# A change to a kernel

A Trainium2 kernel in raw Bass. Each change is traced through the code before it is run; then its result is given, and at the end why.

## The inputs

The reference program's inputs, by name, type and shape:

~~~text
x: float32 [4096, 128]
adj: float32 [4096, 4096]
L0_gnn_h0: float32 [4096, 128]
L0_gnn_a: float32 [256, 1]
L0_gnn_temp: float32 [5]
L1_gnn_weight: float32 [128, 128]
L1_gnn_bias: float32 [128]
L2_gnn_gcn_w: float32 [128, 128]
L2_gnn_gcn_b: float32 [128]
L2_gnn_ln_g: float32 [128]
L2_gnn_ln_b: float32 [128]
L2_gnn_w_in: float32 [128, 512]
L2_gnn_conv_w: float32 [256, 4]
L2_gnn_conv_b: float32 [256]
L2_gnn_w_xp: float32 [256, 40]
L2_gnn_w_dt: float32 [8, 256]
L2_gnn_b_dt: float32 [256]
L2_gnn_A_log: float32 [256, 16]
L2_gnn_D_skip: float32 [256]
L2_gnn_w_out: float32 [256, 128]
L3_gnn_W: float32 [128, 128]
L3_gnn_B: float32 [128]
~~~

## The kernel

This version passes the check below. Parts that the changes do not touch are left out, as marked.

~~~python
from contextlib import ExitStack
import concourse.bass as bass
from concourse import mybir
ALU = mybir.AluOpType
ACT = mybir.ActivationFunctionType
AX_X = mybir.AxisListType.X
F32, BF16, F16 = mybir.dt.float32, mybir.dt.bfloat16, mybir.dt.float16
F8, U8, I32 = mybir.dt.float8e4, mybir.dt.uint8, mybir.dt.int32
RMAX = bass.bass_isa.ReduceOp.max
P = 128
N = 4096
D = 128
NT = N // P
BANK = 512
COLS = D + 3
ALPHA = 0.2
THRESH = 1e-6
EPS = 1e-5
SUMSCALE = 16384.0
HALFMAX = 30000.0
ROWNORM = 11.32
SPREAD = 14.0
DI = 256
NH = DI // P
DS = 16
DTR = 8
KC = 4
T = 1024
NCH = N // T
TB = T // BANK
TPC = T // P
class Chain:
    def __init__(self, eng, sem):
        self.eng, self.sem, self.start, self.per = eng, sem, 0, None
    def begin(self, idx=0, per=None):
        self.idx, self.k = idx, 0
        self.per = self.per if per is None else per
    def __call__(self, ins):
        self.k += 1
        ins.then_inc(self.sem, 1)
        at = self.start + self.k
        if self.per is not None:
            at = at + self.idx * self.per
        self.eng.wait_ge(self.sem, at)
    def end(self):
        if self.per is None:
            self.per = self.k
        assert self.per == self.k
    def close(self, n=1):
        self.start += n * self.per
        self.per = None
def build(nc, A, out):
    ctx = ExitStack()
    with ctx:
        ctx.enter_context(nc.allow_non_contiguous_dma(reason="a few small vectors go to one element a partition"))
        sb = lambda n, s, d: ctx.enter_context(nc.sbuf_tensor(n, s, d))
        sem = lambda n: ctx.enter_context(nc.semaphore(n))
# ... lines 58 to 96 left out
        EE = sb("EE", [P, 2, NT], F32)
# ... lines 98 to 109 left out
        sc = sb("sc", [P, 48], F32)
        stat = sb("stat", [P, 4], F32)
        red = sb("red", [P, 4], F32)
        ta = sb("ta", [P, 2, 2 * COLS], F32)
# ... lines 114 to 121 left out
        xn = sb("xn", [P, 2, D], F32)
        x3t = sb("x3t", [P, D], F32)
        flag = sb("flag", [P, 1], I32)
        W3, b3row = ones, a2rep
        outt = xn
        cwrow = s1r[:, 0, 0:2 * DI * KC].bitcast(F32)
        dbcs = mT[0:DTR + 2 * DS, 0, :].bitcast(F32)
        PS = ctx.enter_context(nc.psum_tensor("PS", [P, 8, BANK], F32))
        stS = nc.dram_tensor("scratch_s1T", [NT, P, N], U8).ap()
        stM = nc.dram_tensor("scratch_mT", [NT, P, N], U8).ap()
        f2d = nc.dram_tensor("scratch_f2", [1, N], F32).ap()
        bcd = nc.dram_tensor("scratch_bc", [2 * DS, N], F32).ap()
# ... lines 134 to 138 left out
        S = {n: sem(n) for n in (
            "pad", "s_f2d", "s_flag", "s_x", "s_w", "s_id", "s_tr0", "s_xT", "s_f", "s_fc", "s_col", "s_red", "s_ex", "s_exd", "s_y0", "s_y0a", "s_init",
            "v_chain", "a_chain", "g_chain", "p_w",
            "adj0", "adj1", "a_s1", "a_adjT", "a_adjE", "a_s1Tp", "a_s1E", "a_s2", "a_prod", "a_ta", "a_tail", "a_feat", "a_low", "a_spl", "a_stS0", "a_stS1", "a_stM0", "a_stM1",
# ... lines 143 to 146 left out
            "m_dA", "m_dBu", "m_h", "m_st", "m_hC", "m_y", "m_yg", "m_yo", "m_o", "m_var", "m_std", "m_x3", "m_out0", "m_out1", "m_s0")}
        S.update({"g_" + n: sem("g_" + n) for n in ("bar", "in", "adj", "ask", "did", "rows", "tr", "trE", "prod", "end",
                                                    "hx", "hT", "hE", "px", "pT", "pE", "py", "pd", "fin", "var", "std", "out")})
        def passed(eng):
            eng.sem_inc(S["pad"], 1)
# ... lines 152 to 160 left out
        PER = NH * DS
        def chunks(eng, chunk, c0):
            chunk(c0, 0)
            with eng.Fori(1, NCH) as a:
                chunk(a + c0 if c0 else a, a)
        def bank2(b):
            return PS[:, b:b + TB, :].rearrange("p b n -> p (b n)")
        def mamba_sync(q, c0):
            def chunk(c, a):
# ... lines 170 to 187 left out
                for t in range(TPC):
                    q.wait_ge(S["m_x3"], c * TPC + t + 1)
                    passed(q)
                    q.dma_start(out_rows[bass.ds(a * TPC + t, 1)].rearrange("o p d -> (o p) d"), outt[:, t % 2, :]).then_inc(S[f"m_out{t % 2}"], 16)
            chunks(q, chunk, c0)
        def mamba_pe(p, c0):
            p.wait_ge(S["m_s0"], 4 if c0 else 2)
            def chunk(c, a):
                p.wait_ge(S["m_o"], c * TPC)
                for h in range(NH):
                    for b in range(TB):
                        for k in range(KC):
                            ins = p.matmul(PS[:, TB * h + b, :], wtap[:, k, h * P:(h + 1) * P], h2T[:, bass.ds(a * T + (b * BANK + k), BANK)], start=(k == 0), stop=(k == KC - 1))
                    ins.then_inc(S["m_x"], 1)
                for h in range(NH):
                    for b in range(TB):
                        ins = p.matmul(PS[:, 4 + TB * h + b, :], win[:, DI + h * P:DI + (h + 1) * P], h2T[:, bass.ds(a * T + (b * BANK + KC - 1), BANK)], start=True, stop=True)
                    ins.then_inc(S["m_z"], 1)
                p.wait_ge(S["m_u"], c * NH + NH)
                for b in range(TB):
                    for h in range(NH):
                        ins = p.matmul(PS[0:DTR + 2 * DS, b, :], wxp[:, h, :], u[:, h, b * BANK:(b + 1) * BANK], start=(h == 0), stop=(h == NH - 1))
                ins.then_inc(S["m_dbc"], 1)
                p.wait_ge(S["m_dbcE"], c + 1)
                p.wait_ge(S["m_sz"], c * NH + NH)
                for h in range(NH):
                    for b in range(TB):
                        ins = p.matmul(PS[:, 4 + TB * h + b, :], wdt[:, h * P:(h + 1) * P], dbcs[0:DTR, b * BANK:(b + 1) * BANK], start=True, stop=True)
                    ins.then_inc(S["m_dt"], 1)
                for i in range(PER):
                    h = i % NH
                    p.wait_ge(S["m_hC"], c * PER + i + 1)
                    for b in range(TB):
                        ins = p.matmul(PS[:, TB * h + b, :], idf[:], hC[:, i % 2, b * BANK:(b + 1) * BANK], start=(i < NH), stop=(i >= PER - NH))
                    ins.then_inc(S["m_y"], 1)
                p.wait_ge(S["m_yg"], c * NH + NH)
                p.wait_ge(S["m_sp"], c * NH + NH)
                for t in range(TPC):
                    bank = 4 + t % 4
                    if t >= 4:
                        p.wait_ge(S["m_o"], c * TPC + t - 3)
                    for h in range(NH):
                        ins = p.matmul(PS[:, bank, 0:D], dtu[:, h, t * P:(t + 1) * P], wout[:, h, :], start=(h == 0), stop=(h == NH - 1))
                    ins.then_inc(S["m_yo"], 1)
            chunks(p, chunk, c0)
# ... lines 233 to 273 left out
            def chunk(c, a):
                g.wait_ge(S["m_dtu"], c * NH + NH)
                for i in range(PER):
                    n, h = i // NH, i % NH
                    if h == 0:
                        g.wait_ge(S[f"m_B{n % 2}"], c * (8 * DS) + 16 * (n // 2 + 1))
                    if i < 2:
                        g.wait_ge(S["m_h"], c * PER)
                    else:
                        g.wait_ge(S["m_h"], c * PER + i - 1)
                    g.tensor_tensor(dBu[:, i % 2, :], dtu[:, h, :], Br[:, n % 2, :], ALU.mult).then_inc(S["m_dBu"], 1)
            chunks(g, chunk, c0)
        def mamba_vector(v, ct, norm, c0):
            def chunk(c, a):
                ct.begin(a, 4 * NH + (7 if c0 else 6) * TPC)
                for h in range(NH):
                    v.wait_ge(S["m_sp"], c * NH + h + 1)
                    ct(v.scalar_tensor_tensor(out=dt[:, h, :], in0=sp[:, 0, :], scalar=1.0, in1=sp2[:, 0, :], op0=ALU.subtract, op1=ALU.subtract))
                    ct(v.tensor_tensor(dt[:, h, :], sp[:, 1, :], dt[:, h, :], ALU.subtract))
                    ct(v.tensor_tensor(dt[:, h, :], dt[:, h, :], sp2[:, 1, :], ALU.add))
                    v.tensor_tensor(dtu[:, h, :], dt[:, h, :], u[:, h, :], ALU.mult).then_inc(S["m_dtu"], 1)
                def readout(i):
                    n, h = i // NH, i % NH
                    if h == 0:
                        v.wait_ge(S[f"m_C{n % 2}"], c * (8 * DS) + 16 * (n // 2 + 1))
                    if i < 2:
                        v.wait_ge(S["m_y"], c * PER)
                    else:
                        v.wait_ge(S["m_y"], c * PER + i - 1)
                    v.wait_ge(S["m_h"], c * PER + i + 1)
                    v.tensor_tensor(hC[:, i % 2, :], hh[:, i % 2, :], Cr[:, n % 2, :], ALU.mult).then_inc(S["m_hC"], 1)
                    v.tensor_copy(state[:, i:i + 1], hh[:, i % 2, T - 1:T]).then_inc(S["m_st"], 1)
                for i in range(PER):
                    v.wait_ge(S["m_dA"], c * PER + i + 1)
                    v.wait_ge(S["m_dBu"], c * PER + i + 1)
                    v.wait_ge(S["m_st"], c * PER + (i - 1 if i >= 2 else 0))
                    v.tensor_tensor_scan(hh[:, i % 2, :], dA[:, i % 2, :], dBu[:, i % 2, :], state[:, i:i + 1], ALU.mult, ALU.add).then_inc(S["m_h"], 1)
                    if i:
                        readout(i - 1)
                readout(PER - 1)
                v.wait_ge(S["m_y"], c * PER + PER)
                v.wait_ge(S["m_st"], c * PER + PER)
                for h in range(NH):
                    ct(v.scalar_tensor_tensor(out=u[:, h, :], in0=u[:, h, :], scalar=dskip[:, h:h + 1], in1=bank2(TB * h), op0=ALU.mult, op1=ALU.add))
                    v.tensor_tensor(dtu[:, h, :], u[:, h, :], sz[:, h, :], ALU.mult).then_inc(S["m_yg"], 1)
                for t in range(TPC):
                    r = xs[:, bass.ds(a * TPC + t, 1), :].rearrange("p o d -> p (o d)")
                    v.wait_ge(S["m_yo"], c * TPC + t + 1)
                    ct(v.tensor_tensor(tb[:, 0:D], PS[:, 4 + t % 4, 0:D], r, ALU.add))
                    v.sem_inc(S["m_o"], 1)
                    ct(norm("m", tb[:, 0:D], x3t[:], 0, c * 2 * TPC + 2 * t + 1))
                    if c0:
                        passed(v)
                        ct(v.tensor_copy(r, x3t[:]))
                    if t >= 2:
                        v.wait_ge(S[f"m_out{t % 2}"], c * 64 + 16 * (t // 2))
                    else:
                        v.wait_ge(S[f"m_out{t % 2}"], c * 64)
                    norm("m", x3t[:], outt[:, t % 2, :], 1, c * 2 * TPC + 2 * t + 2).then_inc(S["m_x3"], 1)
                    v.wait_ge(S["m_x3"], c * TPC + t + 1)
                ct.end()
            chunks(v, chunk, c0)
            ct.close(NCH)
        A0, A1 = adjt[:, 0, :], adjt[:, 1, :]
        GT = s1r[:, :, :].rearrange("p a n -> p (a n)").bitcast(F32)
        KEYS1, KEYS2, CONV, GCN, DIST = range(5)
        ASKS = [2, 2, 1, 1, 3]
        RHS = [xs, feat, feat, feat, feat]
        STEPS = [17, 14, 7, 6, 6]
        NEG = -9000000000000000.0
        def if_general(eng, body):
            eng.wait_ge(S["s_flag"], 1)
            r = eng.value_load(flag[0:1, 0:1])
            with eng.If(r > 0):
                eng.drain().then_inc(S["g_bar"], 1)
                eng.wait_ge(S["g_bar"], 5)
                body(eng)
        def general_sync(q):
            q.dma_start(xs[:, :, :], A["x"].rearrange("(t p) d -> p t d", p=P)).then_inc(S["g_in"], 16)
            q.dma_start(f2row[:, 0:N], f2d[0].partition_broadcast(P)).then_inc(S["g_in"], 16)
            q.dma_start(W3[:], A["L3_gnn_W"]).then_inc(S["g_in"], 16)
            q.dma_start(b3row[:], A["L3_gnn_B"].partition_broadcast(P)).then_inc(S["g_in"], 16)
            for m in range(5):
                if m == DIST:
                    mamba_sync(q, NCH)
                    for par in range(2):
                        q.wait_ge(S[f"m_out{par}"], 16 * NT)
                with q.Fori(0, NT) as it:
                    q.wait_ge(S["g_end"], it + (1 + m * NT))
                    passed(q)
                    if m == KEYS2:
                        q.dma_start(h0t[:, 0, :], h0_rows[bass.ds(it, 1)].rearrange("o p d -> (o p) d")).then_inc(S["g_adj"], 16)
                    q.dma_start(A0, adj_rows[bass.ds(it, 1)].rearrange("o p n -> (o p) n")).then_inc(S["g_adj"], 16)
                    if m == DIST:
                        q.wait_ge(S["g_fin"], it + 2)
                        passed(q)
                        q.dma_start(out_rows[bass.ds(it, 1)].rearrange("o p d -> (o p) d"), outt[:, 0, :]).then_inc(S["g_out"], 16)
            q.wait_ge(S["g_out"], 16 * NT)
        def general_pe(p):
            def product(m):
                with p.Fori(0, NT) as it:
                    p.wait_ge(S["g_rows"], it + (1 + m * NT))
                    for g in range(8):
                        if g >= 2:
                            p.wait_ge(S["g_trE"], it * 8 + (8 * m * NT + g - 1))
                        for k in range(4):
                            j = 4 * g + k
                            src = A0 if m in (CONV, GCN) else A1
                            ins = p.transpose(PS[:, 4 + g % 2, k * P:(k + 1) * P], src[:, j * P:(j + 1) * P], idf[:])
                        ins.then_inc(S["g_tr"], 1)
                    p.wait_ge(S["g_trE"], it * 8 + (8 * m * NT + 8))
                    for j in range(NT):
                        ins = p.matmul(PS[:, 0, 0:D], GT[:, j * P:(j + 1) * P], RHS[m][:, j, :], start=(j == 0), stop=(j == NT - 1))
                    ins.then_inc(S["g_prod"], 1)
                    if m == GCN:
                        p.wait_ge(S["g_hx"], it + 1)
                        p.transpose(PS[:, 6, 0:P], xn[:, 0, :], idf[:]).then_inc(S["g_hT"], 1)
            def project(k, W):
                with p.Fori(0, NT) as t:
                    p.wait_ge(S["g_px"], t + (1 + k * NT))
                    p.transpose(PS[:, 4, 0:P], xn[:, 0, :], idf[:]).then_inc(S["g_pT"], 1)
                    p.wait_ge(S["g_pE"], t + (1 + k * NT))
                    p.matmul(PS[:, 5, 0:D], xTt[:, 0, :], W[:], start=True, stop=True).then_inc(S["g_py"], 1)
            product(KEYS1)
            product(KEYS2)
            project(0, W1)
            product(CONV)
            project(1, Wg)
            product(GCN)
            mamba_pe(p, NCH)
            project(2, W3)
            product(DIST)
        def general_scalar(s, ch):
            def product(m):
                with s.Fori(0, NT) as it:
                    asks = [sum(ASKS[:m]) * NT]
                    def asked():
                        asks[0] += 1
                        s.wait_ge(S["g_ask"], it * ASKS[m] + asks[0])
                    if m in (KEYS1, KEYS2):
                        asked()
                        s.activation(A1, A1, ACT.Exp, bias=tc[:, 1:2], accum_out=tc[:, 2:3]).then_inc(S["g_did"], 1)
                    if m == KEYS1:
                        asked()
                        s.activation(A0, A1, ACT.Square, accum_out=tc[:, 3:4]).then_inc(S["g_did"], 1)
                    if m == DIST:
                        asked()
                        s.activation(A1, A1, ACT.Square, bias=tc[:, 1:2]).then_inc(S["g_did"], 1)
                        asked()
                        s.activation(A1, A1, ACT.Exp, scale=-2.0).then_inc(S["g_did"], 1)
                    for g in range(8):
                        s.wait_ge(S["g_tr"], it * 8 + (8 * m * NT + g + 1))
                        s.activation(GT[:, g * BANK:(g + 1) * BANK], PS[:, 4 + g % 2, :], ACT.Copy).then_inc(S["g_trE"], 1)
                    if m != KEYS1:
                        asked()
                        s.activation(rstd[:, 0:1], mv[:, 1:2], ACT.Sqrt, bias=sc[:, 12:13]).then_inc(S["g_did"], 1)
                    if m == GCN:
                        s.wait_ge(S["g_hT"], it + 1)
                        s.activation(h2T[:, bass.ds(it * P + 3, P)], PS[:, 6, 0:P], ACT.Identity, scale=lng[:, 0:1], bias=lnb[:, 0:1]).then_inc(S["g_hE"], 1)
            def project(k):
                with s.Fori(0, NT) as t:
                    s.wait_ge(S["g_pT"], t + (1 + k * NT))
                    s.activation(xTt[:, 0, :], PS[:, 4, 0:P], ACT.Copy).then_inc(S["g_pE"], 1)
            product(KEYS1)
            product(KEYS2)
            s.wait_ge(S["g_fin"], 1)
            s.activation(dsc[:], dinv[:], ACT.Sqrt).then_inc(S["g_std"], 1)
            project(0)
            product(CONV)
            project(1)
            product(GCN)
            mamba_scalar(s, ch, NCH)
            project(2)
            product(DIST)
        def general_gpsimd(g):
            mamba_gpsimd(g, NCH)
        def general_vector(v, ct, norm):
            row = lambda ap, t: ap[:, bass.ds(t, 1), :].rearrange("p o d -> p (o d)")
            z = tb[:, 0:D]
            def product(m):
                asks = [0]
                with v.Fori(0, NT) as it:
                    one = lambda ap: ap[:, bass.ds(it, 1)]
                    base = sum(ASKS[:m]) * NT
                    ct.begin(it, STEPS[m])
                    def ask(ins):
                        asks[0] += 1
                        ins.then_inc(S["g_ask"], 1)
                        v.wait_ge(S["g_did"], it * ASKS[m] + (base + asks[0]))
                    loads = 2 if m == KEYS2 else 1
                    v.wait_ge(S["g_adj"], it * (16 * loads) + 16 * (loads + (m + (m > KEYS2)) * NT))
                    if m in (KEYS1, KEYS2):
                        if m == KEYS1:
                            ct(v.tensor_reduce(tc[:, 4:5], A0, AX_X, ALU.add))
                            passed(v)
                            ct(v.tensor_copy(one(deg), tc[:, 4:5]))
                        ct(v.tensor_scalar(A1, f2row[:, 0:N], f12[:, bass.ds(it, 1), 0], None, ALU.add))
                        ct(v.scalar_tensor_tensor(out=A1, in0=A1, scalar=ALPHA, in1=A1, op0=ALU.mult, op1=ALU.max))
                        ct(v.tensor_scalar(A0, A0, 0.0, NEG, ALU.is_le, ALU.mult))
                        ct(v.tensor_tensor(A1, A1, A0, ALU.add))
                        ct(v.tensor_reduce(tc[:, 0:1], A1, AX_X, ALU.max))
                        ask(v.tensor_scalar(tc[:, 1:2], tc[:, 0:1], -1.0, None, ALU.mult))
                        if m == KEYS1:
                            ask(v.tensor_copy(tc[:, 0:1], tc[:, 2:3]))
                        v.sem_inc(S["g_rows"], 1)
                    elif m == DIST:
                        ct(v.memset(tc[:, 1:2], -1.0))
                        ask(v.reciprocal(A1, A0))
                        ask(v.tensor_copy(tc[:, 0:1], tc[:, 1:2]))
                        ct(v.scalar_tensor_tensor(out=A1, in0=A0, scalar=1.0, in1=A1, op0=ALU.is_lt, op1=ALU.mult))
                        v.sem_inc(S["g_rows"], 1)
                    else:
                        ct(v.memset(tc[:, 1:2], -1.0))
                        v.sem_inc(S["g_rows"], 1)
                    v.wait_ge(S["g_prod"], it + (1 + m * NT))
                    num = PS[:, 0, 0:D]
                    if m == KEYS1:
                        ct(v.reciprocal(tc[:, 4:5], tc[:, 2:3]))
                        passed(v)
                        ct(v.tensor_copy(one(rden), tc[:, 4:5]))
                        ct(v.tensor_scalar(tc[:, 5:6], tc[:, 3:4], tc[:, 4:5], 0.5, ALU.mult, ALU.mult))
                        ct(v.tensor_scalar(tc[:, 5:6], tc[:, 5:6], tc[:, 4:5], None, ALU.mult))
                        passed(v)
                        ct(v.tensor_copy(one(rsum), tc[:, 5:6]))
                        ct(v.tensor_tensor(tc[:, 6:7], sc[:, 22:23], tc[:, 5:6], ALU.subtract))
                        ct(v.tensor_scalar(z, row(xs, it), tc[:, 6:7], None, ALU.mult))
                        ct(v.scalar_tensor_tensor(out=z, in0=num, scalar=tc[:, 4:5], in1=z, op0=ALU.mult, op1=ALU.add))
                        ct(v.tensor_scalar(tb[:, D:2 * D], z, -THRESH, THRESH, ALU.max, ALU.min))
                        ct(v.tensor_tensor(row(feat, it), z, tb[:, D:2 * D], ALU.subtract))
                    elif m == KEYS2:
                        ct(v.reciprocal(tc[:, 4:5], tc[:, 2:3]))
                        ct(v.tensor_scalar(z, num, tc[:, 4:5], None, ALU.mult))
                        ct(v.scalar_tensor_tensor(out=tb[:, D:2 * D], in0=z, scalar=sc[:, 27:28], in1=row(feat, it), op0=ALU.mult, op1=ALU.add))
                        ct(v.scalar_tensor_tensor(out=z, in0=z, scalar=coe[:, 1:2], in1=row(xs, it), op0=ALU.mult, op1=ALU.add))
                        ct(v.scalar_tensor_tensor(out=z, in0=tb[:, D:2 * D], scalar=one(k2), in1=z, op0=ALU.mult, op1=ALU.add))
                        ct(v.scalar_tensor_tensor(out=z, in0=h0t[:, 0, :], scalar=sc[:, 26:27], in1=z, op0=ALU.mult, op1=ALU.add))
                    elif m == CONV:
                        ct(v.tensor_tensor(z, num, row(feat, it), ALU.add))
                        ct(v.scalar_tensor_tensor(out=z, in0=z, scalar=one(dinv), in1=row(xs, it), op0=ALU.mult, op1=ALU.add))
                        ct(v.tensor_tensor(z, z, b1row[:], ALU.add))
                    elif m == GCN:
                        ct(v.tensor_tensor(z, num, bgrow[:], ALU.add))
                        ct(v.tensor_scalar(z, z, 0.0, None, ALU.max))
                    else:
                        ct(v.tensor_tensor(z, num, row(xs, it), ALU.add))
                    if m != KEYS1:
                        ct(v.bn_stats(bn6[:], z))
                        passed(v)
                        ask(v.bn_aggr(mv[:], bn6[:]))
                        ct(v.reciprocal(rstd[:, 0:1], rstd[:, 0:1]))
                        dst = xn[:, 0, :] if m in (GCN, DIST) else row(xs, it)
                        ct(v.tensor_scalar(dst, z, mv[:, 0:1], rstd[:, 0:1], ALU.subtract, ALU.mult))
                    if m == GCN:
                        v.sem_inc(S["g_hx"], 1)
                        v.wait_ge(S["g_hE"], it + 1)
                    if m == DIST:
                        v.sem_inc(S["g_fin"], 1)
                        v.wait_ge(S["g_out"], it * 16 + 16)
                    passed(v)
                    v.sem_inc(S["g_end"], 1)
                    ct.end()
                ct.close(NT)
            def project(k, scale, bias):
                with v.Fori(0, NT) as t:
                    ct.begin(t, 2)
                    passed(v)
                    ct(v.tensor_copy(xn[:, 0, :], row(xs, t)))
                    v.sem_inc(S["g_px"], 1)
                    v.wait_ge(S["g_py"], t + (1 + k * NT))
                    if scale is not None:
                        ct(v.tensor_scalar(row(feat, t), PS[:, 5, 0:D], scale[:, bass.ds(t, 1)], None, ALU.mult))
                    elif bias is not None:
                        ct(v.tensor_tensor(row(feat, t), PS[:, 5, 0:D], bias, ALU.add))
                    else:
                        passed(v)
                        ct(v.tensor_copy(row(feat, t), PS[:, 5, 0:D]))
                    ct.end()
                ct.close(NT)
            v.wait_ge(S["g_in"], 64)
            v.sem_inc(S["g_end"], 1)
            product(KEYS1)
            ct.begin()
            ct(v.tensor_scalar(k2[:], rsum[:], coe[:, 1:2], sc[:, 25:26], ALU.mult, ALU.add))
            ct.end(); ct.close()
            product(KEYS2)
            ct.begin()
            v.tensor_scalar(dinv[:], deg[:], 1.0, None, ALU.add).then_inc(S["g_fin"], 1)
            v.wait_ge(S["g_std"], 1)
            ct(v.reciprocal(dinv[:], dsc[:]))
            ct.end(); ct.close()
            project(0, dinv, None)
            product(CONV)
            project(1, None, None)
            v.memset(h2T[:, 0:3], 0.0).then_inc(S["m_s0"], 1)
            v.memset(state[:], 0.0).then_inc(S["m_s0"], 1)
            product(GCN)
            mamba_vector(v, ct, norm, NCH)
            project(2, None, b3row[:])
            product(DIST)
        block = ctx.enter_context(nc.Block())
        def tiles(eng, step, n=NT, lag=0):
            head = 4 if lag else 2
            for it in range(head):
                step(it, it % 2, it)
            with eng.Fori(head // 2, n // 2) as i:
                step(i * 2, 0, None)
                step(i * 2 + 1, 1, None)
            for it in range(n, n + lag):
                step(it, it % 2, it)
        @block.sync
        def _(q):
            q.dma_start(xs[:, :, :], A["x"].rearrange("(t p) d -> p t d", p=P)).then_inc(S["s_x"], 16)
            q.dma_start(acol[:], A["L0_gnn_a"].rearrange("(k d) o -> d (k o)", k=2)).then_inc(S["s_x"], 16)
            q.dma_start(adjt[:, 0, :], adj_rows[0]).then_inc(S["adj0"], 16)
            q.dma_start(adjt[:, 1, :], adj_rows[1]).then_inc(S["adj1"], 16)
            n_w = 0
            for dst, src in (
                (coe[:], A["L0_gnn_temp"].partition_broadcast(P)),
                (W1[:], A["L1_gnn_weight"]), (Wg[:], A["L2_gnn_gcn_w"]),
                (b1row[:], A["L1_gnn_bias"].partition_broadcast(P)),
                (bgrow[:], A["L2_gnn_gcn_b"].partition_broadcast(P)),
                (lng[:], A["L2_gnn_ln_g"].rearrange("(p o) -> p o", o=1)),
                (lnb[:], A["L2_gnn_ln_b"].rearrange("(p o) -> p o", o=1)),
                (win[:], A["L2_gnn_w_in"]),
                (cwrow, A["L2_gnn_conv_w"].rearrange("e k -> (e k)").partition_broadcast(P)),
                (convb[:], A["L2_gnn_conv_b"].rearrange("(h p) -> p h", p=P)),
                (wxp[:], A["L2_gnn_w_xp"].rearrange("(h p) n -> p h n", p=P)),
                (wdt[:], A["L2_gnn_w_dt"]),
                (bdt[:], A["L2_gnn_b_dt"].rearrange("(h p) -> p h", p=P)),
                (Aneg[:], A["L2_gnn_A_log"].rearrange("(h p) n -> p h n", p=P)),
                (dskip[:], A["L2_gnn_D_skip"].rearrange("(h p) -> p h", p=P)),
                (wout[:], A["L2_gnn_w_out"].rearrange("(h p) n -> p h n", p=P)),
            ):
                q.dma_start(dst, src).then_inc(S["s_w"], 16)
                n_w += 1
            q.wait_ge(S["s_fc"], 8)
            q.dma_start(f2d, f2row[0:1, 0:N]).then_inc(S["s_f2d"], 16)
            def step(it, par, static):
                q.wait_ge(S["a_s1E"], 4 * (it + 1))
                passed(q)
                q.dma_start(stS[bass.ds(it, 1)].rearrange("o p n -> (o p) n"), s1T[:, par, :].bitcast(U8)).then_inc(S[f"a_stS{par}"], 16)
                q.dma_start(stM[bass.ds(it, 1)].rearrange("o p n -> (o p) n"), mT[:, par, :].bitcast(U8)).then_inc(S[f"a_stM{par}"], 16)
                if static is None or static < NT - 2:
                    q.wait_ge(S["a_s1"], it + 1)
                    passed(q)
                    q.dma_start(adjt[:, par, :], adj_rows[bass.ds(it + 2, 1)].rearrange("o p n -> (o p) n")).then_inc(S[f"adj{par}"], 16)
            step(0, 0, 0)
            step(1, 1, 1)
            with q.Fori(1, NT // 2 - 1) as i:
                step(i * 2, 0, None)
                step(i * 2 + 1, 1, None)
            step(NT - 2, 0, NT - 2)
            step(NT - 1, 1, NT - 1)
            for par in range(2):
                q.wait_ge(S[f"a_stS{par}"], 16 * NT // 2)
                q.wait_ge(S[f"a_stM{par}"], 16 * NT // 2)
            def step(it, par, static):
                if static == 0:
                    q.wait_ge(S["a_prod"], NT)
                    q.wait_ge(S["a_s2"], NT)
                elif static == 1:
                    pass
                else:
# ... lines 637 to 646 left out
                def step(it, par, static):
                    if static == 0:
                        q.wait_ge(S[prev + "_prod"], NT)
                    elif static != 1:
                        q.wait_ge(S[st + "_prod"], it - 1)
                    passed(q)
                    q.dma_start(mT[:, par, :].bitcast(U8), stM[bass.ds(it, 1)].rearrange("o p n -> (o p) n")).then_inc(S[f"{st}_ldM{par}"], 16)
                tiles(q, step)
            mamba_sync(q, 0)
            for par in range(2):
                q.wait_ge(S[f"m_out{par}"], 16 * NT // 2)
            q.wait_ge(S["s_f2d"], 16)
            if_general(q, general_sync)
# ... lines 660 to 733 left out
            def project(st, W, t, par):
                p.wait_ge(S[st + "_x1" if st == "b" else st + "_x"], t + 1)
                if st == "d" and t is not None:
                    p.wait_ge(S["d_xTe"], t)
                p.transpose(PS[:, 4, 0:P], xn[:, par, :], idf[:]).then_inc(S[st + "_xTp"], 1)
                if W is not None:
                    p.wait_ge(S[st + "_xTe"], t + 1)
                    p.wait_ge(S[st + "_low"], t)
                    p.matmul(PS[:, 5, 0:D], xTt[:, par, :], W[:], start=True, stop=True).then_inc(S[st + "_y"], 1)
# ... lines 743 to 763 left out
        def _(g):
# ... lines 765 to 769 left out
            g.wait_ge(S["s_red"], 1)
            g.partition_all_reduce(stat[:], red[:], P, RMAX).then_inc(S["s_red"], 1)
            def step(it, par, static):
                g.wait_ge(S["a_s1E"], 4 * it + 4)
                if static is None or static >= 2:
                    g.wait_ge(S["a_prod"], it - 1)
                passed(g)
                g.tensor_tensor(s2T[:, par, :], mT[:, par, :], s1T[:, par, :], ALU.subtract, saturate=False).then_inc(S["a_s2"], 1)
            tiles(g, step)
            g.wait_ge(S["s_red"], 3)
            g.partition_all_reduce(stat[:], red[:], P, RMAX).then_inc(S["s_red"], 1)
            for st, x in (("b", "b_x1"), ("c", "c_x")):
                def step(it, par, static):
                    g.wait_ge(S[x], it + 1)
                    g.tensor_copy(xs[:, bass.ds(it, 1), :].rearrange("p o d -> p (o d)"), xn[:, par, :]).then_inc(S[st + "_cp"], 1)
# ... lines 785 to 843 left out
            def rstd_step(st, t, par):
                s.wait_ge(S[st + "_var"], t + 1)
                s.activation(rstd[:, par:par + 1], mv[:, 1:2], ACT.Sqrt, bias=sc[:, 12:13]).then_inc(S[st + "_std"], 1)
            def evac_xT(st, t, par, scale):
                s.wait_ge(S[st + "_xTp"], t + 1)
                s.activation(xTt[:, par, :], PS[:, 4, 0:P], ACT.Copy).then_inc(S[st + "_xTe"], 1)
                s.wait_ge(S[st + "_y"], t + 1)
            def step(it, par, static):
                if static is None or static < NT:
                    s.wait_ge(S["b_prod"], it + 1)
                    if static is None or static >= 2:
                        s.wait_ge(S["b_tail"], it - 1)
                    s.activation(ta[:, par, 0:2 * D], PS[:, 2 * par, 0:2 * D], ACT.Copy, scale=g1[:, bass.ds(it, 1)]).then_inc(S["b_ta"], 1)
                    rstd_step("b", it, par)
                if static is None or static >= 2:
                    t, op = it - 2, par
                    evac_xT("b", t, op, None)
                    s.activation(y1[:, bass.ds(t, 1), 0:D].rearrange("p o d -> p (o d)"), PS[:, 5, 0:D], ACT.Copy, scale=dsc[:, bass.ds(t, 1)]).then_inc(S["b_hi"], 1)
            tiles(s, step, lag=2)
            def step(it, par, static):
                if static is None or static < NT:
                    s.wait_ge(S["c_prod"], it + 1)
                    if static is None or static >= 2:
                        s.wait_ge(S["c_x"], it - 1)
                    s.activation(ta[:, par, 0:D], PS[:, par, D:2 * D], ACT.Copy).then_inc(S["c_ta"], 1)
                    rstd_step("c", it, par)
                if static is None or static >= 2:
                    t, op = it - 2, par
                    evac_xT("c", t, op, None)
                    s.activation(y2[:, bass.ds(t, 1), 0:D].rearrange("p o d -> p (o d)"), PS[:, 5, 0:D], ACT.Copy, scale=sc[:, 11:12]).then_inc(S["c_hi"], 1)
            tiles(s, step, lag=2)
            def step(it, par, static):
                if static is None or static < NT:
                    s.wait_ge(S["d_prod"], it + 1)
                    if static is None or static >= 2:
                        s.wait_ge(S["d_x"], it - 1)
                    s.activation(ta[:, par, 0:D], PS[:, par, D:2 * D], ACT.Copy, scale=sc[:, 13:14]).then_inc(S["d_ta"], 1)
                    rstd_step("d", it, par)
                if static is None or static >= 2:
                    t = it - 2
                    s.wait_ge(S["d_xTp"], t + 1)
                    s.activation(h2T[:, bass.ds(t * P + 3, P)], PS[:, 4, 0:P], ACT.Identity, scale=lng[:, 0:1], bias=lnb[:, 0:1]).then_inc(S["d_xTe"], 1)
# ... lines 886 to 889 left out
        def _(v):
# ... lines 891 to 894 left out
            v.tensor_scalar(a2rep[:], ones[:], acol[:, 1:2], None, ALU.mult).then_inc(S["s_col"], 1)
            ch(v.tensor_reduce(red[:, 2:3], xs[:, :, :].rearrange("p t d -> p (t d)"), AX_X, ALU.max))
            ch(v.tensor_reduce(red[:, 3:4], xs[:, :, :].rearrange("p t d -> p (t d)"), AX_X, ALU.min))
            ch(v.tensor_scalar(red[:, 3:4], red[:, 3:4], -1.0, None, ALU.mult))
            ch(v.tensor_tensor(red[:, 2:3], red[:, 2:3], red[:, 3:4], ALU.max))
            v.wait_ge(S["s_w"], 16 * 16)
            ch(v.tensor_tensor(wtap[:, :, :], cwrow.rearrange("p (e k) -> p k e", k=KC),
# ... lines 902 to 906 left out
            v.wait_ge(S["s_f"], 10)
            ch(v.tensor_reduce(sc[:, 6:8], PS[:, 1, 0:2 * D].rearrange("p (k d) -> p k d", k=2), AX_X, ALU.max))
            ch(v.tensor_scalar(nf1[:], f12[:, :, 0], -1.0, None, ALU.mult))
            ch(v.tensor_reduce(red[:, 0:1], f12[:, :, 1], AX_X, ALU.max))
            ch(v.tensor_reduce(red[:, 1:2], f12[:, :, 1], AX_X, ALU.min))
            v.tensor_scalar(red[:, 1:2], red[:, 1:2], -1.0, None, ALU.mult).then_inc(S["s_red"], 1)
            v.wait_ge(S["s_red"], 2)
            ch(v.tensor_scalar(sc[:, 0:1], stat[:, 0:1], -1.0, None, ALU.mult))
            ch(v.tensor_scalar(sc[:, 1:2], stat[:, 0:1], -ALPHA, None, ALU.mult))
            ch(v.tensor_tensor(sc[:, 14:15], stat[:, 0:1], stat[:, 1:2], ALU.add))
            ch(v.tensor_scalar(sc[:, 2:3], stat[:, 2:3], 1e-30, 1.0 / HALFMAX, ALU.max, ALU.mult))
            ch(v.reciprocal(sc[:, 3:4], sc[:, 2:3]))
            ch(v.tensor_scalar(sc[:, 4:5], sc[:, 2:3], SUMSCALE, None, ALU.mult))
            ch(v.tensor_scalar(sc[:, 5:6], sc[:, 2:3], SUMSCALE * 2.0, None, ALU.mult))
            ch(v.tensor_scalar(Ea[:], f12[:, :, 0], stat[:, 0:1], None, ALU.add))
            ch(v.tensor_scalar(Ea2[:], Ea[:], 1.0 - ALPHA, 0.0, ALU.mult, ALU.min))
            ch(v.tensor_scalar(Eb2[:], Ea[:], ALPHA - 1.0, 0.0, ALU.mult, ALU.min))
            v.memset(sc[:, 12:13], EPS).then_inc(S["s_ex"], 1)
            v.wait_ge(S["s_exd"], 1)
# ... lines 926 to 929 left out
            ch(v.tensor_tensor(EE2[:], EE[:], EE[:], ALU.mult))
            ch(v.tensor_scalar(sc[:, 8:10], sc[:, 8:10], 1e-30, ROWNORM / HALFMAX, ALU.max, ALU.mult))
            ch(v.reciprocal(sc[:, 10:12], sc[:, 8:10]))
            ch(v.tensor_copy(sc[:, 13:14], sc[:, 9:10]))
            ch(v.tensor_scalar(sc[:, 20:25], coe[:, 0:5], -1.0, 1.0, ALU.mult, ALU.add))
# ... lines 935 to 939 left out
                    ch(v.tensor_scalar(y[:, :, c], E[:, k, :], SUMSCALE, None, ALU.mult))
                    ch(v.scalar_tensor_tensor(out=y[:, :, COLS + c], in0=E[:, k, :], scalar=SUMSCALE, in1=y[:, :, c], op0=ALU.mult, op1=ALU.subtract))
                ch(v.memset(y[:, :, D + 2], 1.0))
                ch(v.memset(y[:, :, COLS + D + 2], 0.0))
            for t in range(NT):
                v.wait_ge(S["s_init"], t + 1)
                v.scalar_tensor_tensor(out=y1[:, t, COLS:COLS + D], in0=xs[:, t, :], scalar=Es[:, 0, t:t + 1], in1=y1[:, t, 0:D], op0=ALU.mult, op1=ALU.subtract)
                ins = v.scalar_tensor_tensor(out=y2[:, t, COLS:COLS + D], in0=xs[:, t, :], scalar=Es[:, 1, t:t + 1], in1=y2[:, t, 0:D], op0=ALU.mult, op1=ALU.subtract)
            ins.then_inc(S["s_y0"], 1)
            ch.end(); ch.close()
            ct = Chain(v, S["g_chain"])
            def row(ap, t):
                return ap[:, bass.ds(t, 1), :].rearrange("p o d -> p (o d)")
            def step(it, par, static):
                if static is None or static < NT:
                    ch.begin(it)
                    v.wait_ge(S[f"adj{par}"], (it - par) * 8 + 16)
                    if static is None or static >= 2:
                        v.wait_ge(S["a_s1Tp"], 4 * (it - 1))
                    ch(v.scalar_tensor_tensor(out=s1r[:, par, :], in0=adjt[:, par, :], scalar=0.0, in1=adjt[:, par, :],
                                              op0=ALU.is_gt, op1=ALU.not_equal, accum_out=cnt[:, bass.ds(it, 1)]))
                    v.scalar_tensor_tensor(out=s1r[:, par, :], in0=f2row[:, 0:N], scalar=nf1[:, bass.ds(it, 1)], in1=adjt[:, par, :],
                                           op0=ALU.is_gt, op1=ALU.mult).then_inc(S["a_s1"], 1)
                    ch.end()
                if static is None or static >= 2:
                    t = it - 2
                    one = lambda ap: ap[:, bass.ds(t, 1)]
                    ct.begin(t)
                    Bq = PS[:, 2 * par + 1, 0:2 * COLS]
                    v.wait_ge(S["a_ta"], it - 1)
                    taq = ta[:, par, :]
                    sq = slice(D + 1, D + 2 + COLS, COLS)
                    ct(v.scalar_tensor_tensor(out=tb[:], in0=Bq, scalar=one(Eb), in1=taq, op0=ALU.mult, op1=ALU.add))
                    ct(v.tensor_scalar(tc[:, 0:2], taq[:, sq], one(Ea), None, ALU.mult))
                    ct(v.scalar_tensor_tensor(out=tc[:, 2:4], in0=Bq[:, sq], scalar=one(Eb2), in1=tc[:, 0:2], op0=ALU.mult, op1=ALU.add))
                    ct(v.tensor_copy(tc[:, 6:7], Bq[:, D + 2:D + 3]))
                    ct(v.tensor_tensor(one(deg), PS[:, 2 * par, D + 2:D + 3], tc[:, 6:7], ALU.add))
                    ct(v.tensor_tensor(tc[:, 4:5], tc[:, 2:3], tc[:, 3:4], ALU.add))
                    v.sem_inc(S["a_tail"], 1)
                    ct(v.tensor_tensor(tc[:, 8:8 + D + 1], tb[:, 0:D + 1], tb[:, COLS:COLS + D + 1], ALU.add))
                    ct(v.reciprocal(one(rden), tc[:, 8 + D:9 + D]))
                    ct(v.tensor_scalar(tc[:, 5:6], tc[:, 4:5], one(rden), 0.5 * SUMSCALE, ALU.mult, ALU.mult))
                    ct(v.tensor_scalar(one(rsum), tc[:, 5:6], one(rden), None, ALU.mult))
                    ct(v.tensor_tensor(tc[:, 4:5], sc[:, 22:23], one(rsum), ALU.subtract))
                    ct(v.tensor_tensor(tc[:, 5:6], sc[:, 4:5], one(rden), ALU.mult))
                    ct(v.tensor_scalar(tb[:, 0:D], row(xs, t), tc[:, 4:5], None, ALU.mult))
                    ct(v.scalar_tensor_tensor(out=tb[:, 0:D], in0=tc[:, 8:8 + D], scalar=tc[:, 5:6], in1=tb[:, 0:D], op0=ALU.mult, op1=ALU.add))
                    ct(v.tensor_scalar(tb[:, D:2 * D], tb[:, 0:D], -THRESH, THRESH, ALU.max, ALU.min))
                    v.tensor_tensor(row(feat, t), tb[:, 0:D], tb[:, D:2 * D], ALU.subtract).then_inc(S["a_feat"], 1)
                    v.wait_ge(S["a_spl"], it - 1)
                    for k, y in ((0, y1b), (1, y2b)):
                        ct(v.scalar_tensor_tensor(out=y[:, bass.ds(t, 1), D:2 * D].rearrange("p o d -> p (o d)"), in0=row(feat, t), scalar=Es2[:, k, bass.ds(t, 1)],
                                                  in1=y[:, bass.ds(t, 1), 0:D].rearrange("p o d -> p (o d)"), op0=ALU.mult, op1=ALU.subtract))
                    v.sem_inc(S["a_low"], 1)
                    ct.end()
            tiles(v, step, lag=2)
            ch.close(NT); ct.close(NT)
            ct.begin()
            ct(v.tensor_reduce(red[:, 0:1], cnt[:], AX_X, ALU.add))
            ct(v.tensor_reduce(red[:, 1:2], deg[:], AX_X, ALU.min))
            ct(v.tensor_scalar(red[:, 1:2], red[:, 1:2], 0.5, None, ALU.is_lt))
            ct(v.tensor_scalar(red[:, 2:3], sc[:, 14:15], SPREAD, None, ALU.is_gt))
            v.tensor_tensor(red[:, 3:4], red[:, 1:2], red[:, 2:3], ALU.max).then_inc(S["s_red"], 1)
            v.wait_ge(S["s_red"], 4)
            ct(v.tensor_tensor(stat[:, 0:1], stat[:, 0:1], stat[:, 3:4], ALU.max))
            v.tensor_scalar(flag[:], stat[:, 0:1], 0.5, None, ALU.is_gt).then_inc(S["s_flag"], 1)
            ct(v.tensor_scalar(g1[:], rden[:], sc[:, 5:6], None, ALU.mult))
            ct(v.tensor_tensor(g2[:], g1[:], Eb[:], ALU.mult))
            ct(v.tensor_tensor(g1[:], g1[:], Ea[:], ALU.mult))
            ct(v.tensor_scalar(k2[:], rsum[:], coe[:, 1:2], sc[:, 25:26], ALU.mult, ALU.add))
            ct(v.tensor_scalar(dinv[:], deg[:], 1.0, None, ALU.add))
            v.sem_inc(S["s_ex"], 1)
            v.wait_ge(S["s_exd"], 2)
            ct(v.reciprocal(dinv[:], dsc[:]))
            ct(v.tensor_scalar(dsc[:], dinv[:], sc[:, 10:11], None, ALU.mult))
            ct(v.tensor_scalar(deg[:], dinv[:], sc[:, 8:9], None, ALU.mult))
            v.sem_inc(S["s_ex"], 1)
            ct.end(); ct.close()
            def norm(st, z, dst, par, inc):
                ct(v.bn_stats(bn6[:], z))
                passed(v)
                v.bn_aggr(mv[:], bn6[:]).then_inc(S[st + "_var"], 1)
                v.wait_ge(S[st + "_std"], inc)
                ct(v.reciprocal(rstd[:, par:par + 1], rstd[:, par:par + 1]))
                return v.tensor_scalar(dst, z, mv[:, 0:1], rstd[:, par:par + 1], ALU.subtract, ALU.mult)
            def stepB(it, par, static):
                one = lambda ap: ap[:, bass.ds(it, 1)]
                if static is None or static < NT:
                    masks(it, par, static)
                    ct.begin(it)
                    v.wait_ge(S["b_ta"], it + 1)
                    ct(v.scalar_tensor_tensor(out=tb[:, 0:2 * D], in0=PS[:, 2 * par + 1, 0:2 * D], scalar=one(g2), in1=ta[:, par, 0:2 * D], op0=ALU.mult, op1=ALU.add))
                    v.sem_inc(S["b_tail"], 1)
                    ct(v.tensor_tensor(tb[:, 0:D], tb[:, 0:D], tb[:, D:2 * D], ALU.add))
                    ct(v.scalar_tensor_tensor(out=tb[:, D:2 * D], in0=tb[:, 0:D], scalar=sc[:, 27:28], in1=row(feat, it), op0=ALU.mult, op1=ALU.add))
                    ct(v.scalar_tensor_tensor(out=tb[:, 0:D], in0=tb[:, 0:D], scalar=coe[:, 1:2], in1=row(xs, it), op0=ALU.mult, op1=ALU.add))
                    ct(v.scalar_tensor_tensor(out=tb[:, 0:D], in0=tb[:, D:2 * D], scalar=one(k2), in1=tb[:, 0:D], op0=ALU.mult, op1=ALU.add))
                    v.wait_ge(S[f"b_h{par}"], (it - par) * 8 + 16)
                    ct(v.scalar_tensor_tensor(out=tb[:, 0:D], in0=h0t[:, par, :], scalar=sc[:, 26:27], in1=tb[:, 0:D], op0=ALU.mult, op1=ALU.add))
                    if static is None or static >= 2:
                        v.wait_ge(S["b_xTp"], it - 1)
                        v.wait_ge(S["b_cp"], it - 1)
                    norm("b", tb[:, 0:D], xn[:, par, :], par, it + 1).then_inc(S["b_x1"], 1)
                    v.wait_ge(S["b_x1"], it + 1)
                    ct.end()
                if static is None or static >= 2:
                    lowpart("b", y1, feat, dsc, it - 2)
            def masks(it, par, static):
                v.wait_ge(S[f"b_ldS{par}"], (it - par) * 8 + 16)
                v.wait_ge(S[f"b_ldM{par}"], (it - par) * 8 + 16)
                if static is None or static >= 2:
                    v.wait_ge(S["b_prod"], it - 1)
                passed(v)
                v.tensor_tensor(s2T[:, par, :], mT[:, par, :], s1T[:, par, :], ALU.subtract, saturate=False).then_inc(S["b_s2"], 1)
            def lowpart(st, y, keep, scale, t):
                v.wait_ge(S[st + "_hi"], t + 1)
                sca = scale[:, bass.ds(t, 1)] if keep is not None else scale
                hi = y[:, bass.ds(t, 1), 0:D].rearrange("p o d -> p (o d)")
                low = y[:, bass.ds(t, 1), D:2 * D].rearrange("p o d -> p (o d)")
                if keep is not None:
                    v.tensor_scalar(row(keep, t), PS[:, 5, 0:D], sca, None, ALU.mult)
                v.scalar_tensor_tensor(out=low, in0=PS[:, 5, 0:D], scalar=sca, in1=hi, op0=ALU.mult, op1=ALU.subtract).then_inc(S[st + "_low"], 1)
            tiles(v, stepB, lag=2)
            ct.close(NT)
            def stepC(it, par, static):
                if static is None or static < NT:
                    ct.begin(it)
                    if static == 0:
                        v.wait_ge(S["b_cp"], NT)
                    v.wait_ge(S["c_ta"], it + 1)
                    ct(v.tensor_tensor(tb[:, 0:D], ta[:, par, 0:D], row(feat, it), ALU.add))
# ... lines 1071 to 1083 left out
            def stepD(it, par, static):
                ct.begin(it)
                v.wait_ge(S["d_ta"], it + 1)
                ct(v.scalar_tensor_tensor(out=tb[:, 0:D], in0=PS[:, par, 0:D], scalar=sc[:, 13:14], in1=ta[:, par, 0:D], op0=ALU.mult, op1=ALU.add))
                ct(v.tensor_tensor(tb[:, 0:D], tb[:, 0:D], bgrow[:], ALU.add))
                ct(v.tensor_scalar(tb[:, 0:D], tb[:, 0:D], 0.0, None, ALU.max))
                if static is None or static >= 2:
                    v.wait_ge(S["d_xTp"], it - 1)
                norm("d", tb[:, 0:D], xn[:, par, :], par, it + 1).then_inc(S["d_x"], 1)
                v.wait_ge(S["d_x"], it + 1)
                ct.end()
# ... lines 1095 to 1102 left out
_INS = ['x', 'adj', 'L0_gnn_h0', 'L0_gnn_a', 'L0_gnn_temp', 'L1_gnn_weight', 'L1_gnn_bias', 'L2_gnn_gcn_w', 'L2_gnn_gcn_b', 'L2_gnn_ln_g', 'L2_gnn_ln_b', 'L2_gnn_w_in', 'L2_gnn_conv_w', 'L2_gnn_conv_b', 'L2_gnn_w_xp', 'L2_gnn_w_dt', 'L2_gnn_b_dt', 'L2_gnn_A_log', 'L2_gnn_D_skip', 'L2_gnn_w_out', 'L3_gnn_W', 'L3_gnn_B']
_OUTS = [((4096, 128), 'float32')]
def kernel(**inputs):
# ... lines 1106 to 1111 left out
    for name in _INS:
        a = _np.ascontiguousarray(inputs[name])
        arrays[f"in_{name}_dram"] = a
        args[name] = nc.dram_tensor(f"in_{name}_dram", a.shape, _mybir.dt.from_np(a.dtype), kind="ExternalInput").ap()
    shape, dtype = _OUTS[0]
    out = nc.dram_tensor("out_0_dram", shape, _mybir.dt.from_np(_np.dtype(dtype)), kind="ExternalOutput").ap()
# ... lines 1118 to 1121 left out
~~~

## The check

Each version is built for the chip and then run in the instruction-level simulator with its race detector on. The run must end, and the outputs must be finite and agree with the reference within bounds. A version can fail by a data race, a semaphore race, a deadlock, NaN or inf, wrong values, a read of memory that it has not written, or a refusal by the build. The simulator fills memory that was never written with NaN and refuses most reads of bytes that still belong to an earlier tile. The race detector takes semaphore waits and drains, with what follows from them, as order. Queue order serves between TensorE's matmuls and transposes, except in the row-tile case below; on another engine it does not order a compute instruction's write after an earlier compute instruction's read, whatever the distance. It also counts as data races, when nothing orders them, two engines on one PSUM bank and 32-partition quadrant, reads included; two matmuls from different row tiles of one tiling mode into one bank and quadrant; and two Pool instructions in which different Q7 cores both read or both write the same 16 partitions, the cores being counted from each operand's start partition. A wait on an engine's compute instruction covers its earlier compute instructions. Most reads of SBUF or PSUM bytes last written under another tensor's name are refused, padding included.

## Change 1, to the kernel above

~~~diff
--- before.py
+++ after.py
@@ -339,7 +339,7 @@
         KEYS1, KEYS2, CONV, GCN, DIST = range(5)
         ASKS = [2, 2, 1, 1, 3]
         RHS = [xs, feat, feat, feat, feat]
-        STEPS = [17, 14, 7, 6, 6]
+        STEPS = [17, 14, 7, 6, 9]
         NEG = -9000000000000000.0
         def if_general(eng, body):
             eng.wait_ge(S["s_flag"], 1)
@@ -400,6 +400,7 @@
             product(CONV)
             project(1, Wg)
             product(GCN)
+            p.wait_ge(S["g_hE"], NT)
             mamba_pe(p, NCH)
             project(2, W3)
             product(DIST)
@@ -478,7 +479,10 @@
                         v.sem_inc(S["g_rows"], 1)
                     elif m == DIST:
                         ct(v.memset(tc[:, 1:2], -1.0))
-                        ask(v.reciprocal(A1, A0))
+                        ct(v.tensor_scalar(A1, A0, 0.0, 0.001, ALU.is_equal, ALU.mult))
+                        ct(v.tensor_tensor(A1, A1, A0, ALU.add))
+                        ct(v.reciprocal(A1, A1))
+                        ask(v.tensor_scalar(A1, A1, -10000.0, 10000.0, ALU.max, ALU.min))
                         ask(v.tensor_copy(tc[:, 0:1], tc[:, 1:2]))
                         ct(v.scalar_tensor_tensor(out=A1, in0=A0, scalar=1.0, in1=A1, op0=ALU.is_lt, op1=ALU.mult))
                         v.sem_inc(S["g_rows"], 1)
@@ -568,6 +572,8 @@
             v.memset(state[:], 0.0).then_inc(S["m_s0"], 1)
             product(GCN)
             mamba_vector(v, ct, norm, NCH)
+            for par in range(2):
+                v.wait_ge(S[f"m_out{par}"], 16 * NT)
             project(2, None, b3row[:])
             product(DIST)
         block = ctx.enter_context(nc.Block())
@@ -1002,7 +1008,7 @@
             v.tensor_tensor(red[:, 3:4], red[:, 1:2], red[:, 2:3], ALU.max).then_inc(S["s_red"], 1)
             v.wait_ge(S["s_red"], 4)
             ct(v.tensor_tensor(stat[:, 0:1], stat[:, 0:1], stat[:, 3:4], ALU.max))
-            v.tensor_scalar(flag[:], stat[:, 0:1], 0.5, None, ALU.is_gt).then_inc(S["s_flag"], 1)
+            v.tensor_scalar(flag[:], stat[:, 0:1], -1.0, None, ALU.is_gt).then_inc(S["s_flag"], 1)
             ct(v.tensor_scalar(g1[:], rden[:], sc[:, 5:6], None, ALU.mult))
             ct(v.tensor_tensor(g2[:], g1[:], Eb[:], ALU.mult))
             ct(v.tensor_tensor(g1[:], g1[:], Ea[:], ALU.mult))
~~~

### Trace

1. The diff, hunk by hunk.
 - `STEPS[4]` goes from 6 to 9: the DIST chain count on `g_chain`.
 - `general_pe` gains `p.wait_ge(S["g_hE"], NT)` before `mamba_pe`, which touches banks 0-7 and `h2T`.
 - DIST replaces one reciprocal with four vector steps on `A1`, `A0` (adjt halves).
 - `general_vector` gains waits on `m_out0`, `m_out1` for 16*NT before `project(2)`, which writes `xn`, the same bytes as `outt`.
 - The `flag` threshold goes from 0.5 to -1.0, so every engine enters the general body.

2. Count for DIST: memset, `tensor_scalar`, `tensor_tensor`, `reciprocal`, masked `scalar_tensor_tensor` make 5. `z` makes 6, and `bn_stats`, `reciprocal`, final `tensor_scalar` make 9. `STEPS[4]` = 9, so `assert self.per == self.k` holds. The asks are clamp, copy and `bn_aggr`: 3 = `ASKS[4]`.

3. The other counts are held by the same `assert` while the program is traced, whether or not the branch runs. KEYS1 has 7 + 10 = 17, KEYS2 5 + 6 + 3 = 14, CONV 1 + 3 + 3 = 7, GCN 1 + 2 + 3 = 6. The mamba chain with c0 has 4 per half, and per t 1 + 3 + 1 + 2 = 7. All match.

4. DIST values. With A0 = 0, A1 = 0.001, reciprocal 1000, clamp unchanged, `Square` with bias -1 gives 998001, and `Exp` with scale -2 gives 0. With A0 = 1, 1 gives exp(0) = 1, then `is_lt` masks it to 0. No inf remains. Each in-place step ends in a `ct` wait or a `g_did` wait. Scalar waits for `g_ask` at it*3 + 192 + 1 and + 2 (192 = 6*32); vector waits for the same numbers on `g_did`.

5. Does the branch entry order everything? `stat` is at least 0, so flag = 1. All five engines drain, increment `g_bar` and wait for 5. Sync has already waited for `m_out` at 256 and `s_f2d` at 16, so no store of the first pass is open.

6. Loads: `g_in` reaches 64 with four DMAs, and vector waits for 64. `g_adj` thresholds at it = 0 are 16, 16*(2+32) = 544, 16*(1+96) = 1552, 2064 and 2576. The loads issued per product are 32, 64, 32, 32, 32, giving totals before each of 0, 32, 96, 128, 160. Every threshold is the full total, also at it = 31. `g_end` at DIST, it = 0 needs 129 = 1 + 4*32, reached at the end of GCN.

7. PE, scalar and vector inside a product. Banks 4 and 5 are rewritten for g >= 2 only after `g_trE` reaches g - 1, for example 1 at g = 2. At g = 0 of the next trip the previous eight were awaited. GT is rewritten after a `g_tr` of the new trip, which follows the old matmuls in the PE queue. Bank 0 is rewritten after the next `g_rows`, past the chained vector read. A0 is reloaded after `g_end`, hence after `g_prod`.

8. Could GCN leak into mamba on PE? Banks 4/5 are covered by `g_trE`. Bank 6 and the last write of `h2T` belong to scalar, covered by `g_hE` at 32. Vector's last read of bank 0 precedes `g_hx`, which leads to `g_hT` and `g_hE`. The new wait closes all three. The GCN loop increments it 32 times, so it can be met. `m_s0` 4 comes from the two memsets.

9. Could `project(2)` overwrite a store in flight? Each parity gets 16 stores per pass, 32 in all, so 512 = 16*NT; the wait is reachable and full. The Trainium skill's DMA page takes only a full increment as landing. In mid pass c = 5, t = 4 the wait is 5*64 + 32 = 352: 22 stores, the last being t = 2 of that chunk, as needed.

10. Projects: vector copies to `xn`, PE transposes to bank 4, scalar fills `xTt`, PE writes bank 5, vector reads it. The next copy follows `g_py`, the next matmul `g_px` and `g_pE`. W3 and `b3row` arrived with `g_in`. Final stores wait for `g_fin` it + 2 (one earlier increment stood for `dinv`), and vector waits for `g_out` it*16 + 16 before rewriting `xn`.

11. Values on the general path: the softmax is shifted by the row maximum, `rsum` is half the sum of the squares over den squared, degrees are recomputed, and mamba writes `xs` before `project(2)`. For a 0/1 adjacency the distance weights are zero and the output is the norm of `xs`, as in the fast path.

12. Parts of `mamba_scalar`, `mamba_sync`, `chunk`, `step`, `stepC` and the aliases are left out; nothing is assumed of them. Operands of the new vector steps are fp32 SBUF, legal there.

13. No fault was found. The riskiest new access is the mamba matmul reading `h2T` and writing bank 6, closed by `p.wait_ge(S["g_hE"], NT)`. The forecast is a pass, with the unseen second-pass lines as the remaining risk.

Verdict before the run: it passes the check (chance of passing: 77 in 100).

### Result

The version passed the check.

## Why change 1 passed

A near version failed with a data race:

~~~text
RaceCondition: Single-core race (core 0)
WRITE(xn) without proper synchronization with prior op READ(xn) that updates m_out0 to 512, but this WRITE only waited on m_out0 >= 496. The prior op is SDMA packets on HWDGE queue of SP (qSPDynamicHW) engines 0,1,2,3,4,5,6,7,8,9,10,11,12,13,14,15 (#765 on engine 0).
Prior Instruction I-1281 :  SP DMACopy out=[dt.float32@out_0_dram_set:R[SP_tmp_1279][[128, 128], [1, 128]], R64[SP_bcreg1_lo:SP_bcreg1_hi]] in=[dt.float32@xn_set:[[256, 128], [1, 128]], R64[SP_bcreg1_lo:SP_bcreg1_hi]] queue=qSPDynamicHW mode=Copy oob_is_err=True cce_op=AluOpType.bypass single_packet=False ant_dge_precooked=True  update:S[m_out0]+=16
[cut]
~~~

From that version to this one:

~~~diff
--- before.py
+++ after.py
@@ -340,5 +340,5 @@
         ASKS = [2, 2, 1, 1, 3]
         RHS = [xs, feat, feat, feat, feat]
-        STEPS = [17, 14, 7, 6, 6]
+        STEPS = [17, 14, 7, 6, 9]
         NEG = -9000000000000000.0
         def if_general(eng, body):
@@ -480,5 +480,8 @@
                     elif m == DIST:
                         ct(v.memset(tc[:, 1:2], -1.0))
-                        ask(v.reciprocal(A1, A0))
+                        ct(v.tensor_scalar(A1, A0, 0.0, 0.001, ALU.is_equal, ALU.mult))
+                        ct(v.tensor_tensor(A1, A1, A0, ALU.add))
+                        ct(v.reciprocal(A1, A1))
+                        ask(v.tensor_scalar(A1, A1, -10000.0, 10000.0, ALU.max, ALU.min))
                         ask(v.tensor_copy(tc[:, 0:1], tc[:, 1:2]))
                         ct(v.scalar_tensor_tensor(out=A1, in0=A0, scalar=1.0, in1=A1, op0=ALU.is_lt, op1=ALU.mult))
@@ -570,4 +573,6 @@
             product(GCN)
             mamba_vector(v, ct, norm, NCH)
+            for par in range(2):
+                v.wait_ge(S[f"m_out{par}"], 16 * NT)
             project(2, None, b3row[:])
             product(DIST)
~~~

`outt = xn`, so the last parity-0 row store of the second mamba pass still reads `xn` when `project(2, None, b3row[:])` first writes `xn[:, 0, :]`. Inside `mamba_vector` the last parity-0 wait, at c = 7 and t = 6, is 7*64 + 48 = 496. It covers every earlier store but not the one issued after that tile. Each parity gets 16 stores a pass and 32 in all, so only 16*NT = 512 covers the last. The new `v.wait_ge(S[f"m_out{par}"], 16 * NT)` supplies it on the writing engine. Sync's own wait for the same value, before its DIST loop, does not hold vector back at `project(2)`; vector first depends on it through `g_adj` in DIST, after the `xn` writes of `project(2)`.

The near version lacks those two lines. Its message gives exactly this pair: a WRITE of `xn` that waited for 496 against the DMA read that brings `m_out0` to 512. The rule comes from the message; the Trainium skill's DMA page agrees that only the full increment means the transfer is over.

The kernel before the change has the same gap. What likely protected it is the 0.5 threshold on `flag`, which kept the general branch from running on the test inputs (not run). In the first pass, sync waits for 256 on both parities before it joins `g_bar`.

On a chip. No chip run of this version is shown, and a pass in the simulator leaves that open.

The trace in hindsight. The forecast was right. Step 9 decided it: 32 stores a parity, 512 in all, awaited in full before `xn` is rewritten; the near version's message confirms that this wait is needed. One statement is false. Step 8: "`m_s0` 4 comes from the two memsets"; the two printed memsets in `general_vector` add 2, and the other 2 must come from the first pass, in lines left out. Step 13 named the `h2T` and bank 6 access as the riskiest; the pair that the near run exposed is the one of step 9. Step 12 rightly left the omitted lines of the second pass open; the pass settles them for the simulator.

To carry over. When a change makes a formerly skipped branch run, compare the last wait inside each store loop with the final store count, and check that the engine that next writes the aliased buffer waits for the full count itself, or for an increment that another engine makes after waiting for it, as sync does with `g_bar`.
